# A change to a kernel

A Trainium2 kernel in raw Bass. Each change is traced through the code before it is run; then its result is given, and at the end why.

## The inputs

From the reference program:

~~~python
kernel_name = 'mk_gnn_resnorm_d2_gnn_r32_dc1c50'
~~~

The reference program's inputs, by name, type and shape:

~~~text
x: float32 [3125, 64]
src: int32 [103125]
dst: int32 [103125]
edge_type_32: int32 [103125]
L0_gnn_W: float32 [64, 64]
L0_gnn_b: float32 [64]
L1_gnn_basis: float32 [30, 64, 64]
L1_gnn_coeff: float32 [32, 30]
L1_gnn_self_weight: float32 [64, 64]
L1_gnn_bias: float32 [64]
~~~

## The kernel

This version passes the check below. Parts that the changes do not touch are left out, as marked.

~~~python
from contextlib import ExitStack
import concourse.bass as bass
from concourse import mybir
N, D, E, R, B = 3125, 64, 103125, 32, 30
LO, HI = 125, 25
P = 128
J = 4
GE = J * P
NG = -(-E // GE)
C = -(-NG // P)
GP = C * P
NPAIR = NG // 2
NQUAD = NG // 4
ONE = LO
W = 18
KW = W * HI
ND = N + 19
Q2 = 2
KW2 = Q2 * LO
ROUND = 12582912.0
FAR = -1048576.0
EPS = 1e-5
TOPVAL = 1024.0
TINY = 1e-30
HALVES = ((0, HI // 2 + 1), (HI // 2 + 1, HI))
RW = (R + 1) * D
KEYS, LOS, KEY2, ROWS = range(4)
def build(nc, x, src, dst, typ, w, b, basis, coeff, selfw, bias, out):
    fp32, i32 = mybir.dt.float32, mybir.dt.int32
    fp16 = mybir.dt.float16
    ALU, ACT, AX = mybir.AluOpType, mybir.ActivationFunctionType, mybir.AxisListType
    ctx = ExitStack()
    with ctx:
        def sb(name, shape, dt):
            return ctx.enter_context(nc.sbuf_tensor(name, shape, dt))
        def sem(name):
            return ctx.enter_context(nc.semaphore(name))
        rel_dram = nc.dram_tensor("rel_dram", (R, D, D), fp32, kind="Internal").ap()
        count_dram = nc.dram_tensor("count_dram", (HI, N), fp16, kind="Internal").ap()
        deg_dram = nc.dram_tensor("deg_dram", (N,), fp32, kind="Internal").ap()
        table = nc.dram_tensor("table", (N * R, D), fp32, kind="Internal").ap()
        adj = sb("adj", [P, HI, ND], fp16)
        adj_flat = adj[:, :, :].rearrange("p h n -> p (h n)")
        def inside(first_hi, words, dt=fp32):
            start = first_hi * ND
            return adj_flat[:, start:start + 2 * words].bitcast(dt)
        TM = C * GE
        TAIL = 12
        def tm(n, dt=fp32):
            start = 18 * ND + n * 2 * TM
            return adj_flat[:, start:start + 2 * TM].bitcast(dt)
# ... lines 52 to 54 left out
        LISTS = 18 * ND + 3 * 2 * TM
# ... lines 56 to 62 left out
        oh2 = inside(0, 2 * J * KW2).rearrange("p (s j k) -> p s j k", s=2, j=J)
        got = inside(13, 4 * J * D).rearrange("p (s j d) -> p s j d", s=4, j=J)
        acc = inside(4, (HI + Q2) * D)
        y = inside(7, HI * D).rearrange("p (h d) -> p h d", h=HI)
        iota_2 = inside(9, KW2)
        y2 = inside(10, HI * D).rearrange("p (h d) -> p h d", h=HI)
        u0 = sb("u0", [P, 2 * RW], fp16)
        split1 = u0[:, 0:HI * 2 * D].rearrange("p (h d) -> p h d", h=HI)
        xT = u0[0:D, 0:2 * J * P * 2].bitcast(fp32).rearrange("p (s n) -> p s n", s=2)
        rel16 = u0[:, :].rearrange("p (k n) -> p k n", k=2)
# ... lines 73 to 80 left out
        key2 = sb("key2", [P, J, GP], fp32)
        rows = sb("rows", [P, J, GP], fp32)
        prop = sb("prop", [P, HI, D], fp32)
        xs = sb("xs", [P, HI, D], fp32)
# ... lines 85 to 90 left out
        ident = sb("ident", [P, P], fp32)
        sm = sb("sm", [P, 6], fp32)
        sm2 = sb("sm2", [P, 6], fp32)
        tabl = sb("tabl", [D, GP], i32)
        bases, columns = tabl[0:1, :], tabl[32:33, :]
        cnts = sb("cnts", [1, 2], fp32)
        passes = sb("passes", [1, 2], i32)
        dinv = sb("dinv", [P, HI], fp32)
        dinv2 = sb("dinv2", [P, HI], fp32)
        rind = sb("rind", [P, HI], fp32)
        divisor = sb("divisor", [P, HI], fp32)
        deg = sb("deg", [P, HI], fp32)
# ... lines 103 to 110 left out
        top = sb("top", [P, 2], fp32)
# ... lines 112 to 117 left out
        idx = sb("idx", [P, 4, J], i32)
        count_part = split1[:, :, 0:HI]
# ... lines 120 to 124 left out
        ps = ctx.enter_context(nc.psum_tensor("ps", [P, 8, 512], fp32))
# ... lines 126 to 129 left out
        s_c0, s_ident, s_const, s_eid = (sem(n) for n in ("s_c0", "s_ident", "s_const", "s_eid"))
        s_head, s_wt, s_relps, s_relsb, s_xT, s_xTs, s_xw, s_xws = (sem(n) for n in ("s_head", "s_wt", "s_relps", "s_relsb", "s_xT", "s_xTs", "s_xw", "s_xws"))
        d_step = sem("d_step")
        s_keysF, s_keyT, s_keysb, s_rowT, s_rows, s_zero = (sem(n) for n in ("s_keysF", "s_keyT", "s_keysb", "s_rowT", "s_rows", "s_zero"))
        key_ready, win_done, win_free = (sem(n) for n in ("key_ready", "win_done", "win_free"))
        s_deg, s_prop, s_hop, s_hopfree, s_split2, s_var, s_std = (sem(n) for n in ("s_deg", "s_prop", "s_hop", "s_hopfree", "s_split2", "s_var", "s_std"))
        s_x1, s_x1ps, s_x1T, s_y, s_ysb, s_selfps, s_selfsb = (sem(n) for n in ("s_x1", "s_x1ps", "s_x1T", "s_y", "s_ysb", "s_selfps", "s_selfsb"))
        s_yout = [sem(f"s_yout{i}") for i in range(4)]
        s_adjfree, s_accz, slot_taken = sem("s_adjfree"), sem("s_accz"), sem("slot_taken")
        oh2_ready, msg_done, msg_free, idx_ready = (sem(n) for n in ("oh2_ready", "msg_done", "msg_free", "idx_ready"))
        s_got = [sem(f"s_got{i}") for i in range(4)]
        s_cnt, s_degp, lo_ready, s_away, s_lo1 = (sem(n) for n in ("s_cnt", "s_degp", "lo_ready", "s_away", "s_lo1"))
        s_id16, s_rel16, s_top, s_topT, s_onetop, s_scale = (sem(n) for n in ("s_id16", "s_rel16", "s_top", "s_topT", "s_onetop", "s_scale"))
        s_fd, s_fv, s_fs, s_fin, s_out = sem("s_fd"), sem("s_fv"), sem("s_fs"), sem("s_fin"), sem("s_out")
        block = ctx.enter_context(nc.Block())
        FULL = E // GE
        TOP = FULL - P
        LAST = E - FULL * GE
        @block.sync
        def _(sp):
            sp.wait_ge(s_pad, 3)
            for a, r, s in ((dst, raw[1], s_dst), (src, raw[0], s_src), (typ, raw[2], s_typ)):
                v = r.rearrange("p (c e) -> p c e", c=C)
                sp.dma_start(v[:, 0, :], a[0:P * GE].rearrange("(p e) -> p e", p=P)).then_inc(s, 16)
                sp.dma_start(v[0:TOP, 1, :], a[P * GE:FULL * GE].rearrange("(p e) -> p e", e=GE)).then_inc(s, 16)
                sp.dma_start(v[TOP:TOP + 1, 1, 0:LAST], a[FULL * GE:E].rearrange("(p e) -> p e", p=1)).then_inc(s, 16)
            sp.wait_ge(s_relsb, 8)
            sp.dma_start(rel_dram.rearrange("r i o -> r (i o)"), rel_sb[0:R, :]).then_inc(s_relw, 16)
            sp.wait_ge(s_relw, 16)
            sp.wait_ge(s_xw, 7)
            sp.dma_start(bvec, b[None, :].to_broadcast([P, D])).then_inc(s_bias, 16)
            sp.dma_start(biasvec, bias[None, :].to_broadcast([P, D])).then_inc(s_bias, 16)
            sp.wait_ge(s_prop, 1)
            sp.dma_start(count_dram[None, :, :], adj[ONE:ONE + 1, :, 0:N]).then_inc(s_cnt, 16)
            sp.wait_ge(s_cnt, 16)
            sp.dma_start(count_part[0:LO], count_dram.rearrange("h (p m) -> p h m", p=LO)).then_inc(s_cnt, 16)
            sp.wait_ge(s_degp, 1)
            sp.dma_start(deg_dram.rearrange("(p m) -> p m", p=LO), degp[0:LO, :]).then_inc(s_cnt, 16)
            sp.wait_ge(s_cnt, 48)
            sp.dma_start(degh, deg_dram.rearrange("(h l) -> h l", l=LO)).then_inc(s_cnt, 16)
            sp.wait_ge(s_deg, 1)
            for half in (relF[0:D], relF[D:2 * D]):
                sp.dma_start(half[:, 0:R * D].rearrange("i (r o) -> i r o", r=R), rel_dram.rearrange("r i o -> i r o")).then_inc(s_rel, 16)
                sp.dma_start(half[:, R * D:(R + 1) * D], selfw).then_inc(s_rel, 16)
            tv = table.rearrange("(n r) d -> n (r d)", r=R)
            for q in range(HI):
                for c in range(4):
                    sp.wait_ge(s_ysb, 4 * q + c + 1)
                    sp.dma_start(tv[q * LO:(q + 1) * LO, c * 512:(c + 1) * 512], stage[0:LO, c, :]).then_inc(s_yout[c], 16)
            for k, h in enumerate(HALVES):
                sp.wait_ge(s_fin, k + 1)
                sp.dma_start(out.rearrange("(h l) d -> l h d", l=LO)[:, h[0]:h[1], :], y[0:LO, h[0]:h[1], :]).then_inc(s_out, 16)
            sp.wait_ge(s_out, 32)
        @block.gpsimd
        def _(pool):
            pool.memset(raw[0], 0).then_inc(s_pad, 1)
            pool.memset(raw[1], N - 1).then_inc(s_pad, 1)
            pool.memset(raw[2], 0).then_inc(s_pad, 1)
            pool.memset(ident[:], 0.0).then_inc(s_c0, 1)
            pool.wait_ge(s_c0, 1)
            pool.affine_select(out=ident[:], in_=ident[:], compare_op=ALU.not_equal, fill=1.0, base=0,
                               pattern=[[-1, P]], channel_multiplier=1).then_inc(s_ident, 1)
            pool.iota(eid, [[1, GE]], base=P * GE - E, channel_multiplier=GE,
                      allow_small_or_imprecise_dtypes=True).then_inc(s_eid, 1)
            pool.iota(iota_k[:], [[1, KW]], base=0, channel_multiplier=0, allow_small_or_imprecise_dtypes=True).then_inc(s_const, 1)
            pool.memset(onesrow, 1.0).then_inc(s_c0, 1)
            pool.memset(ohl, 0.0).then_inc(s_c0, 1)
            pool.wait_ge(s_c0, 3)
            pool.memset(ohl[:, :, :, ONE:ONE + 1], 1.0).then_inc(s_lo1, 1)
            pool.nop().then_inc(s_const, 1)
            pool.memset(epsv[:], EPS).then_inc(s_const, 1)
            pool.memset(zero_first, 0.0).then_inc(s_zero, 1)
            pool.wait_ge(s_relw, 16)
            pool.memset(zero_weights, 0.0).then_inc(s_zero, 1)
            pool.wait_ge(s_keysF, 3)
            pool.memset(zero_raw, 0.0).then_inc(s_zero, 1)
            pool.memset(zero_rest, 0.0).then_inc(s_zero, 1)
            pool.wait_ge(s_keyT, 4)
            pool.memset(zero_lists[0], 0.0).then_inc(s_zero, 1)
            pool.wait_ge(s_rows, 1)
            m2 = pool.value_load(passes[0:1, 1:2], min_val=1, max_val=N)
            for c in range(4):
                pool.wait_ge(s_yout[c], 16 * HI)
            pool.iota(iota_2, [[1, KW2]], base=0, channel_multiplier=0, allow_small_or_imprecise_dtypes=True).then_inc(s_const, 1)
            with pool.Fori(0, m2) as v:
                def gather(g, s):
                    pool.wait_ge(idx_ready, v * NG + g + 1)
                    pool.sem_inc(slot_taken, 1)
                    for j in range(J):
                        pool.indirect_dma_start(got[:, s, j, :], None, table,
                                                bass.IndirectOffsetOnAxis(ap=idx[:, s, j:j + 1], axis=0)).then_inc(s_got[s], 16)
                with pool.Fori(0, NQUAD) as i:
                    for s in range(4):
                        gather(i * 4 + s, s)
                for s in range(2):
                    gather(NQUAD * 4 + s, s)
        @block.scalar
        def _(act):
            act.dma_start(wsb, w).then_inc(s_small, 16)
            act.dma_start(cfsb, coeff).then_inc(s_small, 16)
            act.dma_start(xs[0:LO, :, :], x.rearrange("(h l) d -> l h d", l=LO)).then_inc(s_x, 16)
            act.dma_start(basis_sb[0:B, :], basis.rearrange("b i o -> b (i o)")).then_inc(s_basis, 16)
            act.wait_ge(s_head, 2)
            act.copy(wt, ps[0:D, 0, 0:D]).then_inc(s_wt, 1)
            act.copy(cft, ps[0:B, 1, 0:R]).then_inc(s_wt, 1)
            for k in range(8):
                act.wait_ge(s_relps, k + 1)
                act.copy(rel_sb[0:R, k * 512:(k + 1) * 512], ps[0:R, 2 + k % 2, :]).then_inc(s_relsb, 1)
            def x_copy(k):
                n = min(4, HI - 4 * k)
                act.wait_ge(s_xT, k + 1)
                if k >= 2:
                    act.wait_ge(s_xw, k - 1)
                act.copy(xT[:, k % 2, 0:n * LO], ps[0:D, k % 2, 0:n * LO]).then_inc(s_xTs, 1)
            for k in range(7):
# ... lines 245 to 249 left out
                act.wait_ge(s_xw, k + 1)
                act.copy(prop[0:LO, 4 * k:4 * k + n, :], ps[0:LO, 6 + k % 2, 0:n * D].rearrange("p (n d) -> p n d", n=n)).then_inc(s_xws, 1)
            act.wait_ge(s_rows, 1)
            m1 = act.value_load(passes[0:1, 0:1], min_val=1, max_val=N)
            act.wait_ge(s_keysb, 4)
            act.wait_ge(s_const, 3)
            act.wait_ge(s_lo1, 1)
            act.sem_inc(lo_ready, 4)
            with act.Fori(0, m1) as v:
                def distance(g, s):
                    act.wait_ge(lo_ready, v * NG + g + 1)
                    for j in range(J):
                        last = act.activation(away4[:, s, j, :], iota_k[:, 0:LO], ACT.Abs, bias=los[:, j, bass.ds(g, 1)])
                    last.then_inc(s_away, 1)
                def one_hot(g, s):
                    act.wait_ge(s_away, v * NG + g + 1)
                    act.wait_ge(win_done, v * NG + g + 1)
                    act.activation(ohl[:, s, :, 0:LO], away4[:, s, :, :], ACT.Relu, scale=-1.0, bias=1.0).then_inc(lo_ready, 1)
# ... lines 268 to 272 left out
                distance(NG - 1, 1)
                one_hot(NG - 2, 0)
                one_hot(NG - 1, 1)
            act.wait_ge(s_var, 1)
            act.wait_ge(s_const, 3)
            act.activation(dinv[:], deg[:], ACT.Sqrt).then_inc(s_std, 1)
            def deviation(q):
                act.wait_ge(s_var, q + 2)
                act.activation(rstd[0:LO, q % 2:q % 2 + 1], mv[0:LO, 2 * (q % 2) + 1:2 * (q % 2) + 2], ACT.Sqrt, bias=epsv[0:LO, :]).then_inc(s_std, 1)
            deviation(0)
            for q in range(HI):
                act.wait_ge(s_x1ps, q + 1)
                act.copy(x1T[:, q % 2, 0:LO], ps16[:, 0:LO]).then_inc(s_x1T, 1)
                if q < HI - 1:
                    deviation(q + 1)
                for c in range(4):
                    act.wait_ge(s_y, 4 * q + c + 1)
                    if q >= 1:
                        act.wait_ge(s_yout[c], 16 * q)
                    act.activation(stage[0:LO, c, :], ps[0:LO, 3 + c, :], ACT.Copy, scale=scales[0:LO, 3:4]).then_inc(s_ysb, 1)
            act.wait_ge(s_rows, 1)
            m2 = act.value_load(passes[0:1, 1:2], min_val=1, max_val=N)
            with act.Fori(0, m2) as v:
                def number(g, s):
                    act.wait_ge(msg_done, v * NG + g + 1)
                    act.copy(idx[:, s, :], rows[:, :, bass.ds(g, 1)].rearrange("p j o -> p (j o)")).then_inc(idx_ready, 1)
                with act.Fori(0, NQUAD) as i:
                    for s in range(4):
                        number(i * 4 + s, s)
                for s in range(2):
                    number(NQUAD * 4 + s, s)
            def squares(k):
                h = HALVES[k]
                act.wait_ge(s_fv, k + 1)
                act.activation(y2[0:LO, h[0]:h[1], :], y[0:LO, h[0]:h[1], :], ACT.Square).then_inc(s_fs, 1)
            def deviations(k):
                g = var[0:LO, HALVES[k][0]:HALVES[k][1]]
                act.wait_ge(s_fv, 3 + k)
                act.activation(g, g, ACT.Sqrt, bias=epsv[0:LO, :], scale=1.0 / D).then_inc(s_fd, 1)
# ... lines 312 to 316 left out
        def _(pe):
# ... lines 318 to 328 left out
            def greatest(k):
                pe.wait_ge(s_top, k + 1)
                pe.transpose(ps[0:1, 2, 0:P], top[:, k:k + 1], ident[:]).then_inc(s_topT, 1)
                pe.wait_ge(s_onetop, k + 1)
                pe.matmul(ps[:, 2, 0:2], onesrow, one_top[0:1, 2 * k:2 * k + 2], start=True, stop=True).then_inc(s_topT, 1)
# ... lines 334 to 348 left out
            def x_transpose(k):
                n = min(4, HI - 4 * k)
                if k >= 2:
                    pe.wait_ge(s_xTs, k - 1)
                for m in range(n):
                    last = pe.transpose(ps[0:D, k % 2, m * LO:(m + 1) * LO], xs[0:LO, 4 * k + m, :], ident[0:LO, 0:LO])
                last.then_inc(s_xT, 1)
# ... lines 356 to 371 left out
            with pe.Fori(0, m1) as v:
                def window(g, s):
                    o = s % 2
                    pe.wait_ge(lo_ready, v * NG + g + 5)
                    pe.wait_ge(key_ready, v * NG + g + 1)
                    pe.wait_ge(win_free, v * NG + g + 1)
                    for j in range(J):
                        last = pe.matmul(ps[:, o, 0:KW], ohl[:, s, j, :], ohk[:, o, j, :], start=(j == 0), stop=(j == J - 1))
                    last.then_inc(win_done, 1)
                with pe.Fori(0, NQUAD) as i:
                    for s in range(4):
                        window(i * 4 + s, s)
                for s in range(2):
                    window(NQUAD * 4 + s, s)
            greatest(0)
            pe.wait_ge(s_scale, 1)
            pe.wait_ge(s_cnt, 64)
            pe.transpose(ps[0:LO, 2, 0:HI], degh, ident[0:HI, 0:HI]).then_inc(s_deg, 1)
            def hop(q, parts, n):
                if n >= 2:
                    pe.wait_ge(s_hopfree, n - 1)
                for h in range(HI):
                    last = pe.matmul(ps[0:LO, n % 2, 0:2 * D], adj[:, h, q * LO:(q + 1) * LO], parts[:, h, :], start=(h == 0), stop=(h == HI - 1))
                last.then_inc(s_hop, 1)
            pe.wait_ge(s_prop, 2)
            for q in range(HI):
                hop(q, split1, q)
                if q == 4:
                    greatest(1)
            pe.wait_ge(s_split2, HI)
            hop(0, split2, HI)
            hop(1, split2, HI + 1)
            for q in range(HI):
                if q == 0:
# ... lines 406 to 413 left out
                for c in range(4):
                    if q >= 1:
                        pe.wait_ge(s_ysb, 4 * (q - 1) + c + 1)
                    for k in range(2):
                        last = pe.matmul(ps[0:LO, 3 + c, :], x1T[:, q % 2, 0:LO], rel16[:, k, c * 512:(c + 1) * 512], start=(k == 0), stop=(k == 1))
                    last.then_inc(s_y, 1)
                if q >= 1:
                    pe.wait_ge(s_selfsb, q)
                for k in range(2):
                    last = pe.matmul(ps[0:LO, 7, 0:D], x1T[:, q % 2, 0:LO], rel16[:, k, R * D:RW], start=(k == 0), stop=(k == 1))
                last.then_inc(s_selfps, 1)
            m2 = pe.value_load(passes[0:1, 1:2], min_val=1, max_val=N)
            pe.wait_ge(s_selfsb, HI)
            pe.wait_ge(s_ysb, 4 * HI)
            pe.sem_inc(msg_done, 4)
            with pe.Fori(0, m2) as v:
                def add_up(g, s, nth):
                    o = s % 2
                    pe.wait_ge(oh2_ready, v * NG + g + 1)
                    pe.wait_ge(msg_free, v * NG + g + 1)
                    pe.wait_ge(s_got[s], nth * (16 * J))
                    for j in range(J):
                        for h in range(Q2):
                            last = pe.matmul(ps[0:LO, 2 * o + h, 0:D], oh2[:, o, j, h * LO:(h + 1) * LO], got[:, s, j, :],
                                             start=(j == 0), stop=(j == J - 1))
                    last.then_inc(msg_done, 1)
                with pe.Fori(0, NQUAD) as i:
                    for s in range(4):
                        add_up(i * 4 + s, s, v * (NQUAD + (s < 2)) + i + 1)
                for s in range(2):
                    add_up(NQUAD * 4 + s, s, v * (NQUAD + 1) + NQUAD + 1)
        @block.vector
        def _(dve):
            steps = [0]
            def step(ins):
                steps[0] += 1
                ins.then_inc(d_step, 1)
                dve.wait_ge(d_step, steps[0])
            def chunked(a, c):
                return a.rearrange("p (c e) -> p c e", c=C)[:, c, :]
# ... lines 454 to 488 left out
            dve.tensor_scalar(cnts[0:1, 0:1], cnts[0:1, 0:1], 1.0 / W, 0.5 / W - 0.5, ALU.mult, ALU.add)
            step(dve.tensor_scalar(cnts[0:1, 1:2], cnts[0:1, 1:2], 1.0 / KW2, 0.5 / KW2 - 0.5, ALU.mult, ALU.add))
            step(dve.tensor_scalar(cnts[:], cnts[:], ROUND, -ROUND, ALU.add, ALU.add))
            step(dve.tensor_scalar(passes[:], cnts[:], 1.0, None, ALU.add))
            dve.nop().then_inc(s_rows, 1)
            for k, to in enumerate((los, rows, keys, key2)):
                for c in range(C):
# ... lines 496 to 498 left out
                step(last)
                dve.nop().then_inc(s_keysb, 1)
            dve.memset(zero_lists[1], 0.0).then_inc(s_zero, 1)
            m1 = dve.value_load(passes[0:1, 0:1], min_val=1, max_val=N)
            dve.wait_ge(s_const, 3)
            dve.wait_ge(s_zero, 6)
            dve.sem_inc(win_free, 2)
            with dve.Fori(0, m1) as v:
                def one_hots(g, s):
                    for j in range(J):
                        last = dve.tensor_scalar(ohk[:, s, j, :], iota_k[:], keys[:, j, bass.ds(g, 1)], None, ALU.is_equal)
                    last.then_inc(key_ready, 1)
                def add_window(g, s, done):
                    base = dve.value_load(bases[0:1, bass.ds(g, 1)], min_val=0, max_val=N)
                    dve.wait_ge(win_done, done + 4)
                    dve.wait_ge(win_free, done + 1)
                    a = adj[:, :, bass.ds(base, W)]
                    dve.tensor_tensor(a, a, ps[:, s, 0:KW].rearrange("p (n h) -> p h n", h=HI), ALU.add).then_inc(win_free, 1)
# ... lines 517 to 531 left out
            def magnitude(k, of, want):
                step(dve.tensor_reduce(top[:, k:k + 1] if want == P else top[0:want, k:k + 1], of, axis=AX.XY if len(of.shape) == 3 else AX.X, op=ALU.max, apply_absolute_value=True))
                dve.nop().then_inc(s_top, 1)
            def scale(k):
                dve.wait_ge(s_topT, 2 * k + 1)
                a, c = one_top[0:1, 2 * k:2 * k + 1], one_top[0:1, 2 * k + 1:2 * k + 2]
                step(dve.tensor_reduce(a, ps[0:1, 2, 0:P], axis=AX.X, op=ALU.max))
                step(dve.tensor_scalar(c, a, TINY, 1.0 / TOPVAL, ALU.max, ALU.mult))
                step(dve.reciprocal(a, c))
                dve.nop().then_inc(s_onetop, 1)
                dve.wait_ge(s_topT, 2 * k + 2)
                step(dve.tensor_copy(scales[:, 2 * k:2 * k + 2], ps[:, 2, 0:2]))
                dve.nop().then_inc(s_scale, 1)
            dve.wait_ge(s_xws, 7)
            step(dve.memset(top[:], 0.0))
            magnitude(0, prop[0:LO].rearrange("p h d -> p (h d)"), LO)
            scale(0)
            step(dve.tensor_scalar(prop[0:LO], prop[0:LO], scales[0:LO, 0:1], None, ALU.mult))
            dve.wait_ge(s_cnt, 32)
            step(dve.tensor_reduce(degp[0:LO, :], count_part[0:LO].rearrange("p h m -> p m h"), axis=AX.X, op=ALU.add))
            dve.nop().then_inc(s_degp, 1)
            dve.memset(split1, 0.0)
            step(dve.memset(split2, 0.0))
            dve.wait_ge(s_deg, 1)
            step(dve.tensor_scalar(divisor[0:LO, :], ps[0:LO, 2, 0:HI], 1.0, None, ALU.max))
            step(dve.tensor_scalar(deg[0:LO, :], ps[0:LO, 2, 0:HI], 1.0, None, ALU.add))
            dve.nop().then_inc(s_var, 1)
            step(dve.reciprocal(rind[0:LO, :], divisor[0:LO, :]))
            dve.wait_ge(s_std, 1)
            step(dve.reciprocal(dinv[:], dinv[:]))
            dve.tensor_tensor(dinv2[:], dinv[:], dinv[:], ALU.mult)
            dve.tensor_scalar(dinv_s[:], dinv[:], scales[:, 1:2], None, ALU.mult)
            def over_blocks(a):
                return a[0:LO, :, None].to_broadcast([LO, HI, D])
            def two_parts(to, of):
                step(dve.tensor_copy(to(0), of))
                step(dve.tensor_tensor(to(1), of, to(0), ALU.subtract))
            step(dve.tensor_tensor(prop[0:LO], prop[0:LO], over_blocks(dinv), ALU.mult))
            two_parts(lambda k: split1[0:LO, :, k * D:(k + 1) * D], prop[0:LO, :, :])
            dve.nop().then_inc(s_prop, 1)
            step(dve.tensor_tensor(prop[0:LO], prop[0:LO], over_blocks(dinv2), ALU.mult))
            def hop_sum(n):
                dve.wait_ge(s_hop, n + 1)
                step(dve.tensor_reduce(tmp[0:LO, 0, :], ps[0:LO, n % 2, 0:2 * D].rearrange("p (k d) -> p d k", k=2), axis=AX.X, op=ALU.add))
                dve.nop().then_inc(s_hopfree, 1)
            for q in range(HI):
                hop_sum(q)
                step(dve.scalar_tensor_tensor(prop[0:LO, q, :], tmp[0:LO, 0, :], dinv2[0:LO, q:q + 1], prop[0:LO, q, :], ALU.mult, ALU.add))
                two_parts(lambda k: split2[0:LO, q, k * D:(k + 1) * D], prop[0:LO, q, :])
                dve.nop().then_inc(s_split2, 1)
                if q == 3:
                    dve.wait_ge(s_rel, 64)
                    magnitude(1, relF, P)
                if q == 4:
                    scale(1)
            dve.wait_ge(s_bias, 32)
            step(dve.tensor_tensor(prop[0:LO], prop[0:LO], over_blocks(dinv_s), ALU.mult))
            step(dve.tensor_tensor(prop[0:LO], prop[0:LO], bvec[0:LO, None, :].to_broadcast([LO, HI, D]), ALU.add))
            step(dve.tensor_scalar(rel16[:, 0, :], relF, scales[:, 2:3], None, ALU.mult))
            step(dve.scalar_tensor_tensor(rel16[:, 1, :], relF, scales[:, 2:3], rel16[:, 0, :], ALU.mult, ALU.subtract))
            dve.nop().then_inc(s_rel16, 1)
            def self_part(q):
                step(dve.tensor_tensor(xs[0:LO, q, :], x1[0:LO, q % 2, :], biasvec[0:LO, :], ALU.add))
                dve.wait_ge(s_selfps, q + 1)
                dve.scalar_tensor_tensor(xs[0:LO, q, :], ps[0:LO, 7, 0:D], scales[0:LO, 3:4], xs[0:LO, q, :], ALU.mult, ALU.add).then_inc(s_selfsb, 1)
            for q in range(HI):
# ... lines 598 to 607 left out
                two_parts(lambda k: x16[0:LO, q % 2, k, :], x1[0:LO, q % 2, :])
                dve.nop().then_inc(s_x1, 1)
                if q >= 1:
                    self_part(q - 1)
            self_part(HI - 1)
            dve.wait_ge(s_selfsb, HI)
            m2 = dve.value_load(passes[0:1, 1:2], min_val=1, max_val=N)
            a3 = acc[0:LO, 0:HI * D].rearrange("p (h d) -> p h d", h=HI)
            dve.memset(acc[:, HI * D:], 0.0).then_inc(s_accz, 1)
            dve.tensor_tensor(a3, xs[0:LO], over_blocks(divisor), ALU.mult).then_inc(s_accz, 1)
            dve.wait_ge(s_accz, 2)
            dve.wait_ge(s_const, 4)
            dve.sem_inc(msg_free, 2)
            with dve.Fori(0, m2) as v:
                def one_hots2(g, s, n):
                    dve.wait_ge(msg_done, n + 2)
                    dve.tensor_tensor(oh2[:, s, :, :], iota_2[:, None, :].to_broadcast([P, J, KW2]),
                                      key2[:, :, bass.ds(g, 1)].to_broadcast([P, J, KW2]), ALU.is_equal).then_inc(oh2_ready, 1)
                def add_message(g, s, done):
                    col = dve.value_load(columns[0:1, bass.ds(g, 1)], min_val=0, max_val=HI * D)
                    dve.wait_ge(msg_done, done + 4)
                    dve.wait_ge(msg_free, done + 1)
                    a = acc[0:LO, bass.ds(col, Q2 * D)].rearrange("p (q d) -> p q d", q=Q2)
                    dve.tensor_tensor(a, a, ps[0:LO, 2 * s:2 * s + 2, 0:D], ALU.add).then_inc(msg_free, 1)
                one_hots2(0, 0, v * NG + 1)
                with dve.Fori(0, NPAIR - 1) as i:
                    g = i * 2
                    one_hots2(g + 1, 1, v * NG + g + 2)
                    add_message(g, 0, v * NG + g + 1)
                    one_hots2(g + 2, 0, v * NG + g + 3)
                    add_message(g + 1, 1, v * NG + g + 2)
                one_hots2(NG - 1, 1, v * NG + NG)
                add_message(NG - 2, 0, v * NG + NG - 1)
                add_message(NG - 1, 1, v * NG + NG)
                dve.tensor_scalar(key2[:], key2[:], -float(KW2), None, ALU.add).then_inc(s_accz, 1)
                dve.tensor_scalar(columns, columns, float(Q2 * D), float(HI * D), ALU.add, ALU.min).then_inc(s_accz, 1)
                dve.wait_ge(s_accz, v * 2 + 4)
            def over(a, h):
                return a[0:LO, h[0]:h[1], None].to_broadcast([LO, h[1] - h[0], D])
            for h in HALVES:
# ... lines 648 to 665 left out
_INS = ['x', 'src', 'dst', 'edge_type_32', 'L0_gnn_W', 'L0_gnn_b', 'L1_gnn_basis', 'L1_gnn_coeff', 'L1_gnn_self_weight', 'L1_gnn_bias']
def kernel(**inputs):
# ... lines 668 to 673 left out
    for name in _INS:
        a = _np.ascontiguousarray(inputs[name])
        arrays[f"in_{name}"] = a
        args.append(nc.dram_tensor(f"in_{name}", a.shape, _mybir.dt.from_np(a.dtype), kind="ExternalInput").ap())
    out = nc.dram_tensor("out", (N, D), _mybir.dt.float32, kind="ExternalOutput").ap()
# ... lines 679 to 682 left out
~~~

## The check

Each version is built for the chip and then run in the instruction-level simulator with its race detector on. The run must end, and the outputs must be finite and agree with the reference within bounds. A version can fail by a data race, a semaphore race, a deadlock, NaN or inf, wrong values, a read of memory that it has not written, or a refusal by the build. The simulator fills memory that was never written with NaN and refuses most reads of bytes that still belong to an earlier tile.

## Change 1, to the kernel above

~~~diff
--- before.py
+++ after.py
@@ -1,4 +1,5 @@
 from contextlib import ExitStack
+from types import SimpleNamespace
 import concourse.bass as bass
 from concourse import mybir
 N, D, E, R, B = 3125, 64, 103125, 32, 30
@@ -22,6 +23,8 @@
 EPS = 1e-5
 TOPVAL = 1024.0
 TINY = 1e-30
+EXACT = 2048.0
+DEG, HOP1, HOP2 = range(3)
 HALVES = ((0, HI // 2 + 1), (HI // 2 + 1, HI))
 RW = (R + 1) * D
 KEYS, LOS, KEY2, ROWS = range(4)
@@ -38,6 +41,7 @@
         rel_dram = nc.dram_tensor("rel_dram", (R, D, D), fp32, kind="Internal").ap()
         count_dram = nc.dram_tensor("count_dram", (HI, N), fp16, kind="Internal").ap()
         deg_dram = nc.dram_tensor("deg_dram", (N,), fp32, kind="Internal").ap()
+        feature_dram = nc.dram_tensor("feature_dram", (N, D), fp32, kind="Internal").ap()
         table = nc.dram_tensor("table", (N * R, D), fp32, kind="Internal").ap()
         adj = sb("adj", [P, HI, ND], fp16)
         adj_flat = adj[:, :, :].rearrange("p h n -> p (h n)")
@@ -66,6 +70,10 @@
         y = inside(7, HI * D).rearrange("p (h d) -> p h d", h=HI)
         iota_2 = inside(9, KW2)
         y2 = inside(10, HI * D).rearrange("p (h d) -> p h d", h=HI)
+        sources = inside(12, J * GP).rearrange("p (j g) -> p j g", j=J)
+        key2_kept = inside(15, J * GP).rearrange("p (j g) -> p j g", j=J)
+        columns_kept = inside(17, GP, i32)[32:33, :]
+        ones = inside(18, HI * D).rearrange("p (h d) -> p h d", h=HI)
         u0 = sb("u0", [P, 2 * RW], fp16)
         split1 = u0[:, 0:HI * 2 * D].rearrange("p (h d) -> p h d", h=HI)
         xT = u0[0:D, 0:2 * J * P * 2].bitcast(fp32).rearrange("p (s n) -> p s n", s=2)
@@ -94,7 +102,7 @@
         tabl = sb("tabl", [D, GP], i32)
         bases, columns = tabl[0:1, :], tabl[32:33, :]
         cnts = sb("cnts", [1, 2], fp32)
-        passes = sb("passes", [1, 2], i32)
+        passes = sb("passes", [1, 3], i32)
         dinv = sb("dinv", [P, HI], fp32)
         dinv2 = sb("dinv2", [P, HI], fp32)
         rind = sb("rind", [P, HI], fp32)
@@ -135,9 +143,16 @@
         s_deg, s_prop, s_hop, s_hopfree, s_split2, s_var, s_std = (sem(n) for n in ("s_deg", "s_prop", "s_hop", "s_hopfree", "s_split2", "s_var", "s_std"))
         s_x1, s_x1ps, s_x1T, s_y, s_ysb, s_selfps, s_selfsb = (sem(n) for n in ("s_x1", "s_x1ps", "s_x1T", "s_y", "s_ysb", "s_selfps", "s_selfsb"))
         s_yout = [sem(f"s_yout{i}") for i in range(4)]
-        s_adjfree, s_accz, slot_taken = sem("s_adjfree"), sem("s_accz"), sem("slot_taken")
-        oh2_ready, msg_done, msg_free, idx_ready = (sem(n) for n in ("oh2_ready", "msg_done", "msg_free", "idx_ready"))
-        s_got = [sem(f"s_got{i}") for i in range(4)]
+        s_adjfree, s_many, s_manyT, s_flag = (sem(n) for n in ("s_adjfree", "s_many", "s_manyT", "s_flag"))
+        def sum_signals(name):
+            one = SimpleNamespace()
+            one.made, one.stored, one.iota, one.acc, one.step = (sem(f"{name}_{n}") for n in ("made", "stored", "iota", "acc", "step"))
+            one.idx_ready, one.taken, one.oh_ready = (sem(f"{name}_{n}") for n in ("idx_ready", "taken", "oh_ready"))
+            one.done, one.free, one.cleared = (sem(f"{name}_{n}") for n in ("done", "free", "cleared"))
+            one.got = [sem(f"{name}_got{i}") for i in range(4)]
+            return one
+        MSG = sum_signals("msg")
+        EDGE = [sum_signals(n) for n in ("deg", "hop1", "hop2")]
         s_cnt, s_degp, lo_ready, s_away, s_lo1 = (sem(n) for n in ("s_cnt", "s_degp", "lo_ready", "s_away", "s_lo1"))
         s_id16, s_rel16, s_top, s_topT, s_onetop, s_scale = (sem(n) for n in ("s_id16", "s_rel16", "s_top", "s_topT", "s_onetop", "s_scale"))
         s_fd, s_fv, s_fs, s_fin, s_out = sem("s_fd"), sem("s_fv"), sem("s_fs"), sem("s_fin"), sem("s_out")
@@ -171,6 +186,13 @@
             for half in (relF[0:D], relF[D:2 * D]):
                 sp.dma_start(half[:, 0:R * D].rearrange("i (r o) -> i r o", r=R), rel_dram.rearrange("r i o -> i r o")).then_inc(s_rel, 16)
                 sp.dma_start(half[:, R * D:(R + 1) * D], selfw).then_inc(s_rel, 16)
+            sp.wait_ge(s_flag, 1)
+            many = sp.value_load(passes[0:1, 2:3], min_val=0, max_val=1)
+            for k, features in ((DEG, ones), (HOP1, prop), (HOP2, prop)):
+                with sp.Fori(0, many):
+                    sp.wait_ge(EDGE[k].made, 1)
+                    sp.dma_start(feature_dram.rearrange("(h l) d -> l h d", l=LO), features[0:LO, :, :]).then_inc(EDGE[k].stored, 16)
+                    sp.wait_ge(EDGE[k].stored, 16)
             tv = table.rearrange("(n r) d -> n (r d)", r=R)
             for q in range(HI):
                 for c in range(4):
@@ -196,7 +218,6 @@
             pool.memset(ohl, 0.0).then_inc(s_c0, 1)
             pool.wait_ge(s_c0, 3)
             pool.memset(ohl[:, :, :, ONE:ONE + 1], 1.0).then_inc(s_lo1, 1)
-            pool.nop().then_inc(s_const, 1)
             pool.memset(epsv[:], EPS).then_inc(s_const, 1)
             pool.memset(zero_first, 0.0).then_inc(s_zero, 1)
             pool.wait_ge(s_relw, 16)
@@ -206,23 +227,32 @@
             pool.memset(zero_rest, 0.0).then_inc(s_zero, 1)
             pool.wait_ge(s_keyT, 4)
             pool.memset(zero_lists[0], 0.0).then_inc(s_zero, 1)
-            pool.wait_ge(s_rows, 1)
-            m2 = pool.value_load(passes[0:1, 1:2], min_val=1, max_val=N)
+            def gather_all(S, rows_of):
+                m2 = pool.value_load(passes[0:1, 1:2], min_val=1, max_val=N)
+                with pool.Fori(0, m2) as v:
+                    def gather(g, s):
+                        pool.wait_ge(S.idx_ready, v * NG + g + 1)
+                        pool.sem_inc(S.taken, 1)
+                        for j in range(J):
+                            pool.indirect_dma_start(got[:, s, j, :], None, rows_of,
+                                                    bass.IndirectOffsetOnAxis(ap=idx[:, s, j:j + 1], axis=0)).then_inc(S.got[s], 16)
+                    with pool.Fori(0, NQUAD) as i:
+                        for s in range(4):
+                            gather(i * 4 + s, s)
+                    for s in range(2):
+                        gather(NQUAD * 4 + s, s)
+            pool.wait_ge(s_flag, 1)
+            many = pool.value_load(passes[0:1, 2:3], min_val=0, max_val=1)
+            for S in EDGE:
+                with pool.Fori(0, many):
+                    pool.wait_ge(S.made, 1)
+                    pool.iota(iota_2, [[1, KW2]], base=0, channel_multiplier=0, allow_small_or_imprecise_dtypes=True).then_inc(S.iota, 1)
+                    pool.wait_ge(S.stored, 16)
+                    gather_all(S, feature_dram)
             for c in range(4):
                 pool.wait_ge(s_yout[c], 16 * HI)
-            pool.iota(iota_2, [[1, KW2]], base=0, channel_multiplier=0, allow_small_or_imprecise_dtypes=True).then_inc(s_const, 1)
-            with pool.Fori(0, m2) as v:
-                def gather(g, s):
-                    pool.wait_ge(idx_ready, v * NG + g + 1)
-                    pool.sem_inc(slot_taken, 1)
-                    for j in range(J):
-                        pool.indirect_dma_start(got[:, s, j, :], None, table,
-                                                bass.IndirectOffsetOnAxis(ap=idx[:, s, j:j + 1], axis=0)).then_inc(s_got[s], 16)
-                with pool.Fori(0, NQUAD) as i:
-                    for s in range(4):
-                        gather(i * 4 + s, s)
-                for s in range(2):
-                    gather(NQUAD * 4 + s, s)
+            pool.iota(iota_2, [[1, KW2]], base=0, channel_multiplier=0, allow_small_or_imprecise_dtypes=True).then_inc(MSG.iota, 1)
+            gather_all(MSG, table)
         @block.scalar
         def _(act):
             act.dma_start(wsb, w).then_inc(s_small, 16)
@@ -252,7 +282,7 @@
             act.wait_ge(s_rows, 1)
             m1 = act.value_load(passes[0:1, 0:1], min_val=1, max_val=N)
             act.wait_ge(s_keysb, 4)
-            act.wait_ge(s_const, 3)
+            act.wait_ge(s_const, 2)
             act.wait_ge(s_lo1, 1)
             act.sem_inc(lo_ready, 4)
             with act.Fori(0, m1) as v:
@@ -273,9 +303,26 @@
                 distance(NG - 1, 1)
                 one_hot(NG - 2, 0)
                 one_hot(NG - 1, 1)
-            act.wait_ge(s_var, 1)
-            act.wait_ge(s_const, 3)
-            act.activation(dinv[:], deg[:], ACT.Sqrt).then_inc(s_std, 1)
+            def number_all(S, of):
+                m2 = act.value_load(passes[0:1, 1:2], min_val=1, max_val=N)
+                with act.Fori(0, m2) as v:
+                    def number(g, s):
+                        act.wait_ge(S.done, v * NG + g + 1)
+                        act.copy(idx[:, s, :], of[:, :, bass.ds(g, 1)].rearrange("p j o -> p (j o)")).then_inc(S.idx_ready, 1)
+                    with act.Fori(0, NQUAD) as i:
+                        for s in range(4):
+                            number(i * 4 + s, s)
+                    for s in range(2):
+                        number(NQUAD * 4 + s, s)
+            act.wait_ge(s_flag, 1)
+            many = act.value_load(passes[0:1, 2:3], min_val=0, max_val=1)
+            for k in (DEG, HOP1, HOP2):
+                with act.Fori(0, many):
+                    act.wait_ge(EDGE[k].made, 1)
+                    number_all(EDGE[k], sources)
+                if k == DEG:
+                    act.wait_ge(s_var, 1)
+                    act.activation(dinv[:], deg[:], ACT.Sqrt).then_inc(s_std, 1)
             def deviation(q):
                 act.wait_ge(s_var, q + 2)
                 act.activation(rstd[0:LO, q % 2:q % 2 + 1], mv[0:LO, 2 * (q % 2) + 1:2 * (q % 2) + 2], ACT.Sqrt, bias=epsv[0:LO, :]).then_inc(s_std, 1)
@@ -290,17 +337,7 @@
                     if q >= 1:
                         act.wait_ge(s_yout[c], 16 * q)
                     act.activation(stage[0:LO, c, :], ps[0:LO, 3 + c, :], ACT.Copy, scale=scales[0:LO, 3:4]).then_inc(s_ysb, 1)
-            act.wait_ge(s_rows, 1)
-            m2 = act.value_load(passes[0:1, 1:2], min_val=1, max_val=N)
-            with act.Fori(0, m2) as v:
-                def number(g, s):
-                    act.wait_ge(msg_done, v * NG + g + 1)
-                    act.copy(idx[:, s, :], rows[:, :, bass.ds(g, 1)].rearrange("p j o -> p (j o)")).then_inc(idx_ready, 1)
-                with act.Fori(0, NQUAD) as i:
-                    for s in range(4):
-                        number(i * 4 + s, s)
-                for s in range(2):
-                    number(NQUAD * 4 + s, s)
+            number_all(MSG, rows)
             def squares(k):
                 h = HALVES[k]
                 act.wait_ge(s_fv, k + 1)
@@ -383,10 +420,39 @@
                         window(i * 4 + s, s)
                 for s in range(2):
                     window(NQUAD * 4 + s, s)
+            def add_up_all(S):
+                m2 = pe.value_load(passes[0:1, 1:2], min_val=1, max_val=N)
+                pe.sem_inc(S.done, 4)
+                with pe.Fori(0, m2) as v:
+                    def add_up(g, s, nth):
+                        o = s % 2
+                        pe.wait_ge(S.oh_ready, v * NG + g + 1)
+                        pe.wait_ge(S.free, v * NG + g + 1)
+                        pe.wait_ge(S.got[s], nth * (16 * J))
+                        for j in range(J):
+                            for h in range(Q2):
+                                last = pe.matmul(ps[0:LO, 2 * o + h, 0:D], oh2[:, o, j, h * LO:(h + 1) * LO], got[:, s, j, :],
+                                                 start=(j == 0), stop=(j == J - 1))
+                        last.then_inc(S.done, 1)
+                    with pe.Fori(0, NQUAD) as i:
+                        for s in range(4):
+                            add_up(i * 4 + s, s, v * (NQUAD + (s < 2)) + i + 1)
+                    for s in range(2):
+                        add_up(NQUAD * 4 + s, s, v * (NQUAD + 1) + NQUAD + 1)
             greatest(0)
+            pe.wait_ge(s_many, 1)
+            pe.transpose(ps[0:1, 3, 0:P], top[:, 1:2], ident[:]).then_inc(s_manyT, 1)
             pe.wait_ge(s_scale, 1)
             pe.wait_ge(s_cnt, 64)
             pe.transpose(ps[0:LO, 2, 0:HI], degh, ident[0:HI, 0:HI]).then_inc(s_deg, 1)
+            pe.wait_ge(s_flag, 1)
+            many = pe.value_load(passes[0:1, 2:3], min_val=0, max_val=1)
+            def edge_by_edge(k):
+                with pe.Fori(0, many):
+                    pe.wait_ge(EDGE[k].made, 1)
+                    add_up_all(EDGE[k])
+                    pe.wait_ge(EDGE[k].cleared, 1)
+            edge_by_edge(DEG)
             def hop(q, parts, n):
                 if n >= 2:
                     pe.wait_ge(s_hopfree, n - 1)
@@ -394,11 +460,13 @@
                     last = pe.matmul(ps[0:LO, n % 2, 0:2 * D], adj[:, h, q * LO:(q + 1) * LO], parts[:, h, :], start=(h == 0), stop=(h == HI - 1))
                 last.then_inc(s_hop, 1)
             pe.wait_ge(s_prop, 2)
+            edge_by_edge(HOP1)
             for q in range(HI):
                 hop(q, split1, q)
                 if q == 4:
                     greatest(1)
             pe.wait_ge(s_split2, HI)
+            edge_by_edge(HOP2)
             hop(0, split2, HI)
             hop(1, split2, HI + 1)
             for q in range(HI):
@@ -422,26 +490,9 @@
                 for k in range(2):
                     last = pe.matmul(ps[0:LO, 7, 0:D], x1T[:, q % 2, 0:LO], rel16[:, k, R * D:RW], start=(k == 0), stop=(k == 1))
                 last.then_inc(s_selfps, 1)
-            m2 = pe.value_load(passes[0:1, 1:2], min_val=1, max_val=N)
             pe.wait_ge(s_selfsb, HI)
             pe.wait_ge(s_ysb, 4 * HI)
-            pe.sem_inc(msg_done, 4)
-            with pe.Fori(0, m2) as v:
-                def add_up(g, s, nth):
-                    o = s % 2
-                    pe.wait_ge(oh2_ready, v * NG + g + 1)
-                    pe.wait_ge(msg_free, v * NG + g + 1)
-                    pe.wait_ge(s_got[s], nth * (16 * J))
-                    for j in range(J):
-                        for h in range(Q2):
-                            last = pe.matmul(ps[0:LO, 2 * o + h, 0:D], oh2[:, o, j, h * LO:(h + 1) * LO], got[:, s, j, :],
-                                             start=(j == 0), stop=(j == J - 1))
-                    last.then_inc(msg_done, 1)
-                with pe.Fori(0, NQUAD) as i:
-                    for s in range(4):
-                        add_up(i * 4 + s, s, v * (NQUAD + (s < 2)) + i + 1)
-                for s in range(2):
-                    add_up(NQUAD * 4 + s, s, v * (NQUAD + 1) + NQUAD + 1)
+            add_up_all(MSG)
         @block.vector
         def _(dve):
             steps = [0]
@@ -489,7 +540,7 @@
             dve.tensor_scalar(cnts[0:1, 0:1], cnts[0:1, 0:1], 1.0 / W, 0.5 / W - 0.5, ALU.mult, ALU.add)
             step(dve.tensor_scalar(cnts[0:1, 1:2], cnts[0:1, 1:2], 1.0 / KW2, 0.5 / KW2 - 0.5, ALU.mult, ALU.add))
             step(dve.tensor_scalar(cnts[:], cnts[:], ROUND, -ROUND, ALU.add, ALU.add))
-            step(dve.tensor_scalar(passes[:], cnts[:], 1.0, None, ALU.add))
+            step(dve.tensor_scalar(passes[0:1, 0:2], cnts[:], 1.0, None, ALU.add))
             dve.nop().then_inc(s_rows, 1)
             for k, to in enumerate((los, rows, keys, key2)):
                 for c in range(C):
@@ -500,7 +551,7 @@
                 dve.nop().then_inc(s_keysb, 1)
             dve.memset(zero_lists[1], 0.0).then_inc(s_zero, 1)
             m1 = dve.value_load(passes[0:1, 0:1], min_val=1, max_val=N)
-            dve.wait_ge(s_const, 3)
+            dve.wait_ge(s_const, 2)
             dve.wait_ge(s_zero, 6)
             dve.sem_inc(win_free, 2)
             with dve.Fori(0, m1) as v:
@@ -547,14 +598,80 @@
             magnitude(0, prop[0:LO].rearrange("p h d -> p (h d)"), LO)
             scale(0)
             step(dve.tensor_scalar(prop[0:LO], prop[0:LO], scales[0:LO, 0:1], None, ALU.mult))
+            a3 = acc[0:LO, 0:HI * D].rearrange("p (h d) -> p h d", h=HI)
+            def sum_all(S):
+                m2 = dve.value_load(passes[0:1, 1:2], min_val=1, max_val=N)
+                dve.wait_ge(S.iota, 1)
+                dve.sem_inc(S.free, 2)
+                with dve.Fori(0, m2) as v:
+                    def one_hots2(g, s, n):
+                        dve.wait_ge(S.done, n + 2)
+                        dve.tensor_tensor(oh2[:, s, :, :], iota_2[:, None, :].to_broadcast([P, J, KW2]),
+                                          key2[:, :, bass.ds(g, 1)].to_broadcast([P, J, KW2]), ALU.is_equal).then_inc(S.oh_ready, 1)
+                    def add_message(g, s, done):
+                        col = dve.value_load(columns[0:1, bass.ds(g, 1)], min_val=0, max_val=HI * D)
+                        dve.wait_ge(S.done, done + 4)
+                        dve.wait_ge(S.free, done + 1)
+                        a = acc[0:LO, bass.ds(col, Q2 * D)].rearrange("p (q d) -> p q d", q=Q2)
+                        dve.tensor_tensor(a, a, ps[0:LO, 2 * s:2 * s + 2, 0:D], ALU.add).then_inc(S.free, 1)
+                    one_hots2(0, 0, v * NG + 1)
+                    with dve.Fori(0, NPAIR - 1) as i:
+                        g = i * 2
+                        one_hots2(g + 1, 1, v * NG + g + 2)
+                        add_message(g, 0, v * NG + g + 1)
+                        one_hots2(g + 2, 0, v * NG + g + 3)
+                        add_message(g + 1, 1, v * NG + g + 2)
+                    one_hots2(NG - 1, 1, v * NG + NG)
+                    add_message(NG - 2, 0, v * NG + NG - 1)
+                    add_message(NG - 1, 1, v * NG + NG)
+                    dve.tensor_scalar(key2[:], key2[:], -float(KW2), None, ALU.add).then_inc(S.acc, 1)
+                    dve.tensor_scalar(columns, columns, float(Q2 * D), float(HI * D), ALU.add, ALU.min).then_inc(S.acc, 1)
+                    dve.wait_ge(S.acc, v * 2 + 4)
             dve.wait_ge(s_cnt, 32)
             step(dve.tensor_reduce(degp[0:LO, :], count_part[0:LO].rearrange("p h m -> p m h"), axis=AX.X, op=ALU.add))
             dve.nop().then_inc(s_degp, 1)
+            step(dve.tensor_reduce(top[0:LO, 1:2], count_part[0:LO], axis=AX.XY, op=ALU.max))
+            step(dve.tensor_scalar(top[0:LO, 1:2], top[0:LO, 1:2], EXACT, None, ALU.is_ge))
+            dve.nop().then_inc(s_many, 1)
+            dve.wait_ge(s_manyT, 1)
+            step(dve.tensor_reduce(cnts[0:1, 0:1], ps[0:1, 3, 0:P], axis=AX.X, op=ALU.max))
+            step(dve.tensor_copy(passes[0:1, 2:3], cnts[0:1, 0:1]))
+            dve.nop().then_inc(s_flag, 1)
+            many = dve.value_load(passes[0:1, 2:3], min_val=0, max_val=1)
             dve.memset(split1, 0.0)
             step(dve.memset(split2, 0.0))
             dve.wait_ge(s_deg, 1)
             step(dve.tensor_scalar(divisor[0:LO, :], ps[0:LO, 2, 0:HI], 1.0, None, ALU.max))
             step(dve.tensor_scalar(deg[0:LO, :], ps[0:LO, 2, 0:HI], 1.0, None, ALU.add))
+            def edge_by_edge(k, use):
+                with dve.Fori(0, many):
+                    S = EDGE[k]
+                    count = [0]
+                    def then(ins):
+                        count[0] += 1
+                        ins.then_inc(S.step, 1)
+                        dve.wait_ge(S.step, count[0])
+                    then(dve.tensor_scalar(sources, rows[:], 1.0 / R, 0.5 / R - 0.5, ALU.mult, ALU.add))
+                    then(dve.tensor_scalar(sources, sources, ROUND, -ROUND, ALU.add, ALU.add))
+                    then(dve.tensor_copy(key2_kept, key2[:]))
+                    then(dve.tensor_copy(columns_kept, columns))
+                    then(dve.memset(acc, 0.0))
+                    if k == DEG:
+                        then(dve.memset(ones, 1.0))
+                    dve.nop().then_inc(S.made, 1)
+                    sum_all(S)
+                    then(dve.tensor_copy(key2[:], key2_kept))
+                    then(dve.tensor_copy(columns, columns_kept))
+                    use(then)
+                    then(dve.memset(adj_flat[:, :], 0.0))
+                    dve.nop().then_inc(S.cleared, 1)
+            def use_degrees(then):
+                degrees = a3[:, :, 0]
+                then(dve.tensor_scalar(divisor[0:LO, :], degrees, 1.0, None, ALU.max))
+                then(dve.tensor_scalar(deg[0:LO, :], degrees, 1.0, None, ALU.add))
+            def use_sums(then):
+                then(dve.tensor_tensor(prop[0:LO], prop[0:LO], a3, ALU.add))
+            edge_by_edge(DEG, use_degrees)
             dve.nop().then_inc(s_var, 1)
             step(dve.reciprocal(rind[0:LO, :], divisor[0:LO, :]))
             dve.wait_ge(s_std, 1)
@@ -569,6 +686,7 @@
             step(dve.tensor_tensor(prop[0:LO], prop[0:LO], over_blocks(dinv), ALU.mult))
             two_parts(lambda k: split1[0:LO, :, k * D:(k + 1) * D], prop[0:LO, :, :])
             dve.nop().then_inc(s_prop, 1)
+            edge_by_edge(HOP1, use_sums)
             step(dve.tensor_tensor(prop[0:LO], prop[0:LO], over_blocks(dinv2), ALU.mult))
             def hop_sum(n):
                 dve.wait_ge(s_hop, n + 1)
@@ -584,6 +702,7 @@
                     magnitude(1, relF, P)
                 if q == 4:
                     scale(1)
+            edge_by_edge(HOP2, use_sums)
             dve.wait_ge(s_bias, 32)
             step(dve.tensor_tensor(prop[0:LO], prop[0:LO], over_blocks(dinv_s), ALU.mult))
             step(dve.tensor_tensor(prop[0:LO], prop[0:LO], bvec[0:LO, None, :].to_broadcast([LO, HI, D]), ALU.add))
@@ -611,37 +730,10 @@
                     self_part(q - 1)
             self_part(HI - 1)
             dve.wait_ge(s_selfsb, HI)
-            m2 = dve.value_load(passes[0:1, 1:2], min_val=1, max_val=N)
-            a3 = acc[0:LO, 0:HI * D].rearrange("p (h d) -> p h d", h=HI)
-            dve.memset(acc[:, HI * D:], 0.0).then_inc(s_accz, 1)
-            dve.tensor_tensor(a3, xs[0:LO], over_blocks(divisor), ALU.mult).then_inc(s_accz, 1)
-            dve.wait_ge(s_accz, 2)
-            dve.wait_ge(s_const, 4)
-            dve.sem_inc(msg_free, 2)
-            with dve.Fori(0, m2) as v:
-                def one_hots2(g, s, n):
-                    dve.wait_ge(msg_done, n + 2)
-                    dve.tensor_tensor(oh2[:, s, :, :], iota_2[:, None, :].to_broadcast([P, J, KW2]),
-                                      key2[:, :, bass.ds(g, 1)].to_broadcast([P, J, KW2]), ALU.is_equal).then_inc(oh2_ready, 1)
-                def add_message(g, s, done):
-                    col = dve.value_load(columns[0:1, bass.ds(g, 1)], min_val=0, max_val=HI * D)
-                    dve.wait_ge(msg_done, done + 4)
-                    dve.wait_ge(msg_free, done + 1)
-                    a = acc[0:LO, bass.ds(col, Q2 * D)].rearrange("p (q d) -> p q d", q=Q2)
-                    dve.tensor_tensor(a, a, ps[0:LO, 2 * s:2 * s + 2, 0:D], ALU.add).then_inc(msg_free, 1)
-                one_hots2(0, 0, v * NG + 1)
-                with dve.Fori(0, NPAIR - 1) as i:
-                    g = i * 2
-                    one_hots2(g + 1, 1, v * NG + g + 2)
-                    add_message(g, 0, v * NG + g + 1)
-                    one_hots2(g + 2, 0, v * NG + g + 3)
-                    add_message(g + 1, 1, v * NG + g + 2)
-                one_hots2(NG - 1, 1, v * NG + NG)
-                add_message(NG - 2, 0, v * NG + NG - 1)
-                add_message(NG - 1, 1, v * NG + NG)
-                dve.tensor_scalar(key2[:], key2[:], -float(KW2), None, ALU.add).then_inc(s_accz, 1)
-                dve.tensor_scalar(columns, columns, float(Q2 * D), float(HI * D), ALU.add, ALU.min).then_inc(s_accz, 1)
-                dve.wait_ge(s_accz, v * 2 + 4)
+            dve.memset(acc[:, HI * D:], 0.0).then_inc(MSG.acc, 1)
+            dve.tensor_tensor(a3, xs[0:LO], over_blocks(divisor), ALU.mult).then_inc(MSG.acc, 1)
+            dve.wait_ge(MSG.acc, 2)
+            sum_all(MSG)
             def over(a, h):
                 return a[0:LO, h[0]:h[1], None].to_broadcast([LO, h[1] - h[0], D])
             for h in HALVES:
~~~

### Trace

1. Hunks in order.
- Import, `EXACT`, and `DEG, HOP1, HOP2`.
- `feature_dram`, a new DRAM tensor.
- Views `sources` (row 12), `key2_kept` (15), `columns_kept` (17) and `ones` (18), all inside `adj`.
- `passes` grows from two to three int32.
- `s_accz`, `slot_taken`, `s_got` and their kin become the sets `MSG` and `EDGE[0..2]`. `s_many`, `s_manyT` and `s_flag` are new.
- SP: waits for `s_flag`, loads `many`, three `Fori(0, many)` stores.
- Pool: one `s_const` nop is removed, `gather_all` is factored out, and three conditional gathers are added.
- ACT: the `s_const` wait becomes 2, `number_all` is factored out, and three conditional calls are added.
- PE: `add_up_all`, a transpose of `top[:, 1:2]` into bank 3, and `edge_by_edge` three times.
- DVE: `sum_all`, the flag computation, `edge_by_edge` three times, and the tail rewritten on `MSG`.

2. Sizes of the new views. NG = ceil(103125/512) = 202, C = 2, GP = 256, ND = 3144.
- `sources` holds 1024 words, or 2048 halves, inside row 12. `y2` ends at 31440+3200 = 34640, below 37728.
- `got` is 2048 halves from row 13. `key2_kept` stays in row 15 and `columns_kept` takes 512 halves of row 17.
- `ones` takes 3200 halves from 56592, below 78600.
No view leaves `adj`. SBUF grows by 4 bytes. Aliases with views in the omitted lines 52 to 62 and 73 to 80 cannot be read.

3. Semaphore count. Each set has 5+3+3+4 = 15, so four sets make 60, and three more are the flag signals. Ten are removed. The printed remainder is near 60, plus the omitted declarations. This stays below the 256 hardware semaphores on the core, of which some are reserved.

4. Is `s_const` still reachable? Printed increments are the iota of `iota_k` (1), the `epsv` memset (2), and formerly the nop and the late `iota_2`. The printed waits in ACT and DVE ask for 2 before the windows, which is exactly both increments. The second ACT wait, before the `dinv` square root, disappears, but the earlier wait of 2 on that queue already covers `epsv`. The late wait for 4 becomes `MSG.iota` ≥ 1. Waits in omitted lines are unseen.

5. Who writes the flag's bytes? `count_part` lands under `s_cnt` ≥ 32. The new reduce reads [125, 25, 25] fp16 over XY into `top[0:LO, 1:2]`. Partitions 125 to 127 of that column are 0 from `dve.memset(top[:], 0.0)`. The comparison follows a `step` wait, then `s_many`. PE waits `s_many`, 1 and transposes fp32 [128,1] to `ps[0:1, 3, 0:P]`; the increment sits on the transpose. DVE waits `s_manyT`, reduces to `cnts[0:1, 0:1]`, copies to `passes[0:1, 2:3]` and then increments `s_flag`. All readers of the third word on the other engines wait for `s_flag`. The first two words keep their old bytes.

6. Does bank 3 collide? Its printed earlier use ends with the relation copies, before the windows. PE's next writes there are the `y` matmuls, which follow `pe.wait_ge(s_flag, 1)`, hence the DVE read. DVE's bank 2 reads in `scale(0)` precede `s_many`. `magnitude(1, ...)` rewrites `top[:, 1:2]` after DVE's wait on `s_manyT`. Closed.

7. Can the flag chain form a cycle? PE needs `s_many` after `greatest(0)`. DVE gives it after `s_degp`, needing `s_cnt` 32, which SP supplies without the flag. SP then moves deg under `s_degp`, brings `s_cnt` to 64, waits `s_deg`, starts `relF`, and only then waits for `s_flag`. DVE raises `s_flag` before it waits for `s_deg`. ACT waits for `s_flag` before `s_var`, and DVE signals them in that order. No cycle.

8. Value of `many`. The row at `ONE` counts edges per column and block. The mean is 103125/(3125·25) = 1.32, and the flag needs 2048 in one cell. In drawn inputs that is not reached. The preceding kernel keeps these counts in fp16 and passes, which agrees. So `many` = 0 and every `Fori(0, many)` takes zero trips, provided the loop tests before its first trip; its lowering is not printed.

9. Would the conditional body be right if entered? `sum_all` ends a pass with `dve.wait_ge(S.acc, v * 2 + 4)`. For `EDGE[k]` nothing increments `acc` before the loop; the two increments of pass 0 bring it to 2, and the wait asks 4. DVE would stop for ever. This is a genuine latent deadlock, met once the body is entered. Step 8 keeps the drawn inputs away from it.

10. Is the same wait met for `MSG`? The memset of `acc`'s tail and the tensor_tensor into `a3` each increment `MSG.acc`, giving 2. Pass 0 makes 4 and the wait asks 4; pass 1 makes 6 against 6. Closed.

11. Message path by values. PE adds 4 to `MSG.done` after `s_selfsb` and `s_ysb`. `number(0,0)` needs 1, `number(3,3)` needs 4, `number(4,0)` needs 5, meaning group 0 done, so slot reuse is kept. `got[s]` on trip 0 needs 64 = 4·16; group 200 (slot 0) has nth = 51, with 50 quads before it. DVE: `one_hots2(0,0,1)` needs 3, the next 4, group 2 needs 5. `add_message(0,0,1)` needs done 5 and free 2, and free starts at 2. The last, done = 202, needs 206 = 4+202. Same as the removed text under new names.

12. Removed waits. Pool and ACT drop their `s_rows` waits before m2; `s_flag` is raised later on DVE, so it covers them. Pool's `iota_2` still follows all four `s_yout` waits, and DVE waits for `MSG.iota` before any one-hot.

13. Emitted though unexecuted: `dve.memset(adj_flat[:, :], 0.0)` names 25·3144 = 78600 elements in one run. The Trainium skill's SBUF page reports a 16-bit bound on a step, and its ScalarE page a 64K free dimension; for a Vector memset's count it does not say. Builder splitting is also unprinted. This stays an open risk of refusal, not a shown fault. `degrees = a3[:, :, 0]` is [125, 25] with a stride, legal in SBUF.

14. Weighing. The certain fault in the new body, the `S.acc` wait, lies behind a flag that the inputs leave at zero. The riskiest access actually executed is the `passes[0:1, 2:3]` load on five engines, closed by `s_flag` and, on DVE, by its own `step` wait. The 78600-element memset and a zero-trip `Fori` remain the uncertainties. The forecast is that the version passes.

Verdict before the run: it passes the check (chance of passing: 62 in 100).

### Result

The version deadlocked.

~~~text
DeadlockException: Deadlock detected!
simulate(): machine quiescent with 7 timeline(s) still parked — deadlock:
  Core 0: DVE waits for an instruction of its own.
  The program has branches, so an instruction said to be still to come may never run.
  Core 0: DVE is stuck at I-5157 (RegisterAlu, just before kernel.py:663): deg_acc (Sem173) is 2 and must be >= 4. DVE I-5150 (TensorScalarPtr, kernel.py:627) adds 1 on each pass of its loop, and DVE is stuck in that loop at I-5157; 1 more instruction would add to it.
  Core 0: PL is stuck at I-516 (Iota, kernel.py:249): hop1_made (Sem185) is 0 and must be >= 1. DVE I-5202 (EventSemaphore, just before kernel.py:603) would add 1, but comes 27 instructions after I-5157, where DVE is stuck.
  Core 0: ACT is stuck at I-1330 (Activation, kernel.py:325): s_var (Sem138) is 0 and must be >= 1. DVE I-5172 (EventSemaphore, just before kernel.py:676) would add 1, but comes 10 instructions after I-5157, where DVE is stuck; 25 more instructions would add to it.
  Core 0: SP is stuck at I-107 (DMACopy, kernel.py:194): hop1_made (Sem185) is 0 and must be >= 1. DVE I-5202 (EventSemaphore, just before kernel.py:603) would add 1, but comes 27 instructions after I-5157, where DVE is stuck.
  Core 0: PE is stuck at I-2435 (RegisterAlu, just after kernel.py:434): deg_cleared (Sem180) is 0 and must be >= 1. DVE I-5169 (EventSemaphore, just after kernel.py:666) would add 1, but comes 7 instructions after I-5157, where DVE is stuck.
~~~

## Trying a fix

Step 9 found this fault: `deg_acc` is `EDGE[DEG].acc`, holding the 2 of pass 0 against `v * 2 + 4`. Step 8's zero flag did not shield the body. The hop sets repeat the slip. Supplying 2 before `sum_all` mends all three and spares `MSG`.

~~~diff
--- before.py
+++ after.py
@@ -659,4 +659,5 @@
                     if k == DEG:
                         then(dve.memset(ones, 1.0))
+                    dve.sem_inc(S.acc, 2)
                     dve.nop().then_inc(S.made, 1)
                     sum_all(S)
~~~

Each edge set now starts `acc` at 2, so pass 0 reaches the 4 it waits for, as `MSG` does. The other engines had left the DEG sum, so it needs nothing else. The new risk is what the stop hid: restoring the lists, clearing `adj`, both hop bodies and their values. `made`, `stored` and `cleared` order these handovers, and zeroed `adj` makes the later hops add nothing. Hidden aliases remain possible. Chance of passing: 80 in 100.

The patched version passed the check.

The pass confirms that each executed `acc` count now reaches its wait, and that the hidden bodies agree with the reference; no chip ran it. The patch cures the fault and gives up nothing of the change. "Step 8's zero flag did not shield the body" claims too much: the runs do not show whether `many` was 1 or a zero bound still ran the body. If the latter, the guard itself needs mending.

## Why change 1 failed

The rule is plain count arithmetic from the code: a wait above every reachable increment never ends. Before the change the absolute wait served one loop only, and the `acc` tail memset and the multiply into `a3` gave `s_accz` its 2 ahead of it. `sum_all` kept the total but left that start outside the shared code. A chip entering the body would hang too (not run).

The trace in hindsight. Step 9 derived the exact fault, but step 8 had already set it aside: "So `many` = 0 and every `Fori(0, many)` takes zero trips, provided the loop tests before its first trip". Two assumptions went unchecked there: that no cell reaches 2048, argued from a mean of 1.32, and that a zero bound skips the body. The step named the second as unprinted, yet step 14 still ranked the hang behind a flag "that the inputs leave at zero". The end of step 9, "Step 8 keeps the drawn inputs away from it", is false for the same reason: DVE stopped in that body. A mean does not bound a maximum, and fp16 counts in a passing kernel do not fix the largest one.

The code gave a warning: in the printed lines, the earlier `Fori` bounds come from a load with `min_val=1` or are positive constants, while `many` has `min_val=0`. No earlier printed loop showed a zero-trip case.

Step 13's fear of a build refusal over the 78600-element memset did not come about: the failing version was built and simulated, and the patched version keeps that memset. Its opening "Emitted though unexecuted" rests on step 8 as well: with the body entered and the wait satisfied, DVE runs that memset. Steps 4, 7, 10 and 11 hold when recounted. Step 6 misnames PE's next writes to bank 3: in an entered body they are the `add_up` matmuls into `ps[0:LO, 2 * o + h, 0:D]` with o = 1 and h = 1, ahead of the `y` matmuls. They too follow `pe.wait_ge(s_flag, 1)`, so its conclusion stands.

To carry over. When a block is factored out to serve several semaphore sets, recount each absolute wait for every set, including increments made before the shared code. Do not discount a certain hang inside a `Fori` whose bound may be 0 unless both the flag's value and the zero-trip behaviour are settled.
